# A change to a kernel

A Trainium2 kernel in raw Bass. Each change is traced through the code before it is run; then its result is given, and at the end why.

## The inputs

From the reference program:

~~~python
kernel_name = 'mk_rec_standalone_d1_rec_r8_6c65bb'
~~~

The reference program's inputs, by name, type and shape:

~~~text
r_dense_x: float32 [512, 13]
r_cat_idx: int32 [512, 26]
L0_rec_emb_table: float32 [26, 12500, 128]
L0_rec_Wd1: float32 [13, 512]
L0_rec_bd1: float32 [512]
L0_rec_Wd2: float32 [512, 256]
L0_rec_bd2: float32 [256]
L0_rec_Wdf: float32 [256, 128]
L0_rec_bdf: float32 [128]
L0_rec_Wt1: float32 [479, 1024]
L0_rec_bt1: float32 [1024]
L0_rec_Wt2: float32 [1024, 1024]
L0_rec_bt2: float32 [1024]
L0_rec_Wt3: float32 [1024, 512]
L0_rec_bt3: float32 [512]
L0_rec_Wt4: float32 [512, 256]
L0_rec_bt4: float32 [256]
L0_rec_Wo: float32 [256, 1]
L0_rec_bo: float32 [1]
~~~

## The kernel

This version passes the check below.

~~~python
import concourse.bass as bass
from concourse import mybir
from contextlib import ExitStack
F32 = mybir.dt.float32
F32R = mybir.dt.float32r
I32 = mybir.dt.int32
U32 = mybir.dt.uint32
ALU = mybir.AluOpType
ACT = mybir.ActivationFunctionType
P = 128
N_CAT, N_CONT, E, VOCAB = 26, 13, 128, 12500
BATCH = 512
TILES = BATCH // P
BOT = [N_CONT, 512, 256, E]
NZ = N_CAT + 1
HALF = NZ // 2
PAIRS = NZ * HALF
PAIR_CHUNKS = 3
IC = NZ // PAIR_CHUNKS
PC = IC * HALF
TOP = [PAIRS + E, 1024, 1024, 512, 256]
M1, M2, M3 = (n // P for n in TOP[1:4])
HALF2 = TOP[2] // 2
Q = 4
GROUPS = P // Q
NZE = NZ + NZ % 2
GRAM_M = 32 * (Q - 1) + NZE
ROUND = 4
ROUNDS = GROUPS // ROUND
ZG = 4
Z_GROUPS = [(f, min(ZG, N_CAT - f)) for f in range(0, N_CAT, ZG)]
NG = len(Z_GROUPS)
FEATURE_SLOTS = (1, 17)
GRAM_SLOTS = (20, 6 * M1 - 2)
SPLIT_LOADS = M1 + M2 // 2
COLS = {}
_at = 0
for _name, _n in (("bd1", 4), ("bd2", 2), ("bdf", 1), ("bt1", M1), ("bt2", M2), ("bt3", M3), ("bo", 1)):
    COLS[_name] = _at
    _at += _n
N_SMALL = _at
def at_least(engine, sem, n):
    if n > 0:
        engine.wait_ge(sem, n)
def build(nc, x_t, cat_idx, emb, small, rows4, wd1, wd2, wdf, wt1, wt2, wt3, wt4, out):
    ctx = ExitStack()
    with ctx:
        def sb(name, shape, dt=F32, where=ctx):
            return where.enter_context(nc.sbuf_tensor(name, shape, dt))
        def pb(name, shape, dt=F32):
            return ctx.enter_context(nc.psum_tensor(name, shape, dt))
        def sem(name):
            return ctx.enter_context(nc.semaphore(name))
        w1 = sb("w1", [P, PAIR_CHUNKS, TOP[1]])
        w2h = sb("w2h", [P, M1, TOP[2]], F32R)
        w3h = sb("w3h", [P, M2, TOP[3]], F32R)
        with ExitStack() as whole:
            w2 = sb("w2", [P, M1, TOP[2]], where=whole)
            w3 = sb("w3", [P, M2, TOP[3]], where=whole)
        w2l = sb("w2l", [P, M1, TOP[2]], F32R)
        w3l = sb("w3l", [P, M2, TOP[3]], F32R)
        w4 = sb("w4", [P, M3, TOP[4]])
        sm = sb("sm", [P, N_SMALL])
        b4_wo = sb("b4_wo", [P, 2, TOP[4]])
        rows = sb("rows", [P, N_CAT, E])
        zt = sb("zt", [P, GROUPS, 2, Q, 32], F32R)
        s_ij = sb("s_ij", [P, NZ, GROUPS])
        raw = sb("raw", [P, 2, HALF2])
        xt = sb("xt", [P, PAIR_CHUNKS, P])
        dense_t = sb("dense_t", [P, BATCH])
        pre = sb("pre", [P, M1, BATCH])
        ident = sb("ident", [P, P])
        row_of = sb("row_of", [P, TILES, N_CAT], I32)
        act = sb("act", [P, 4, P])
        a3 = sb("a3", [P, M3, P])
        logits = sb("logits", [P, TILES])
        probs = sb("probs", [P, TILES])
        table_warm = sb("table_warm", [P, 1])
        with ExitStack() as start:
            with ExitStack() as first:
                wdf_sb = sb("wdf_sb", [P, 2, BOT[3]], where=first)
                idx = sb("idx", [P, TILES, N_CAT], I32, where=first)
                idx_clip = sb("idx_clip", [P, TILES, N_CAT], I32, where=first)
                idx_neg = sb("idx_neg", [P, TILES, N_CAT], I32, where=first)
                base = sb("base", [P, TILES, N_CAT], I32, where=first)
            xb = sb("xb", [P, NZ + HALF, 32], where=start)
            xw = sb("xw", [P, HALF, 2, HALF], where=start)
            xp = sb("xp", [P, NZ, HALF], where=start)
            sb("gap", [P, 2 * M1 * P - 32 * (NZ + HALF) - 2 * HALF * HALF - PAIRS], where=start)
            w1d = sb("w1d", [P, TOP[1]], where=start)
            wd2_sb = sb("wd2_sb", [P, 4, BOT[2]], where=start)
        a1h = sb("a1h", [P, M1, P], F32R)
        a1l = sb("a1l", [P, M1, P], F32R)
        a2h = sb("a2h", [P, M2, P], F32R)
        a2l = sb("a2l", [P, M2, P], F32R)
        xc = act[:].rearrange("p a b -> p (a b)")[0:N_CONT, :]
        wd1_sb = a3[:].rearrange("p a b -> p (a b)")[0:N_CONT, :]
        h1 = pre[:, 0:4, :]
        h2 = pre[:, 4:6, :]
        z4 = s_ij[:].rearrange("p j g -> p (j g)")[:, 0:2 * TOP[4]].rearrange("p (h n) -> p h n", h=2)
        tp = pb("tp", [P, 2, 512])
        gp = pb("gp", [P, 4, 512])
        mp = pb("mp", [P, 2, 512])
        idx_in = sem("idx_in")
        bottom_in = sem("bottom_in")
        small_in = sem("small_in")
        wd2_in = sem("wd2_in")
        w1d_in = sem("w1d_in")
        w1_in = [sem(f"w1_in{c}") for c in range(PAIR_CHUNKS)]
        w4_in = sem("w4_in")
        rows4_in = sem("rows4_in")
        w_in = [sem(f"w_in{n}") for n in range(SPLIT_LOADS)]
        base_made = sem("base_made")
        ident_made = sem("ident_made")
        zeroed = sem("zeroed")
        idx_step = sem("idx_step")
        gathered = [sem(f"gathered{g}") for g in range(NG)]
        bot_ready = sem("bot_ready")
        bot_out = sem("bot_out")
        pre_ready = sem("pre_ready")
        pre_out = sem("pre_out")
        w_hi = sem("w_hi")
        w_lo = sem("w_lo")
        ft_ready = sem("ft_ready")
        zt_hi = sem("zt_hi")
        zt_lo = sem("zt_lo")
        gram_ready = sem("gram_ready")
        ex_half = sem("ex_half")
        ex_done = sem("ex_done")
        xb_ready = sem("xb_ready")
        xw_ready = sem("xw_ready")
        xp_ready = sem("xp_ready")
        pairs_ready = sem("pairs_ready")
        xt_ready = sem("xt_ready")
        l1_ready = sem("l1_ready")
        l1_out = sem("l1_out")
        a1_hi = sem("a1_hi")
        a2_hi = sem("a2_hi")
        a_lo = sem("a_lo")
        l2_ready = sem("l2_ready")
        l3_ready = sem("l3_ready")
        raw_ready = sem("raw_ready")
        turned = sem("turned")
        relu_act = sem("relu_act")
        relu_dve = sem("relu_dve")
        a3_ready = sem("a3_ready")
        l4_ready = sem("l4_ready")
        z4_ready = sem("z4_ready")
        logits_ready = sem("logits_ready")
        probs_ready = sem("probs_ready")
        out_done = sem("out_done")
        def bias(name, m):
            return sm[:, COLS[name] + m:COLS[name] + m + 1]
        def l1_bank(m):
            return gp[:, m % 5, 0:P] if m % 5 < 4 else mp[:, 0, 0:P]
        def gram_banks(t, r):
            return gp[:, 2 * (r % 2):2 * (r % 2) + 2, :] if t else tp[:, 0:2, :] if r % 3 == 2 else gp[:, 2 * (r % 3):2 * (r % 3) + 2, :]
        def blocks(a, t, r, q):
            n = 2 * Q * NZE
            pairs = gram_banks(t, r)[32 * q:32 * q + NZ, :, 0:2 * n].rearrange("p k (g c) -> p k g c", g=2)
            return pairs[:, :, :, NZE * (Q * a + q):NZE * (Q * a + q) + NZ]
        def sums(r, q):
            return s_ij[32 * q:32 * q + NZ, :, ROUND * r:ROUND * (r + 1)].rearrange("p j (k g) -> p k g j", k=2)
        def zt_features(part, g):
            f0, nf = Z_GROUPS[g]
            return zt[:, :, part, :, f0:f0 + nf].rearrange("p g q f -> p f q g")
        def transposed(g):
            nf = Z_GROUPS[g][1]
            return gp[:, g % 4, 0:nf * P].rearrange("p (f q g) -> p f q g", f=nf, q=Q)
        def zt_dense(part):
            return zt[:, :, part, :, N_CAT].rearrange("p g q -> p q g")
        def dense(t):
            return dense_t[:, t * P:(t + 1) * P].rearrange("p (q g) -> p q g", q=Q)
        def split_weights(n):
            if n < M1:
                return [w[:, n, :] for w in (w2, w2h, w2l)]
            k = 2 * (n - M1)
            return [w[:, k:k + 2, :].rearrange("p k n -> p (k n)") for w in (w3, w3h, w3l)]
        block = ctx.enter_context(nc.Block())
        @block.sync
        def _(sp):
            sp.dma_start(idx[:], cat_idx.rearrange("(t p) c -> p t c", p=P)).then_inc(idx_in, 16)
            sp.dma_start(wd1_sb[:], wd1).then_inc(bottom_in, 16)
            sp.dma_start(xc[:], x_t).then_inc(bottom_in, 16)
            sp.dma_start(sm[:], small).then_inc(small_in, 16)
            sp.dma_start(wd2_sb[:], wd2.rearrange("(k p) n -> p k n", p=P)).then_inc(wd2_in, 16)
            sp.dma_start(wdf_sb[:], wdf.rearrange("(k p) n -> p k n", p=P)).then_inc(wd2_in, 16)
            def load_to_split(n):
                dst = split_weights(n)[0]
                if n < M1:
                    src = wt2[n * P:(n + 1) * P, :]
                else:
                    k = 2 * (n - M1)
                    src = wt3[k * P:(k + 2) * P, :].rearrange("(k p) n -> p k n", p=P)
                    dst = dst.rearrange("p (k n) -> p k n", k=2)
                sp.dma_start(dst, src).then_inc(w_in[n], 16)
            load_to_split(0)
            sp.dma_start(w1d[:], wt1[PAIRS:PAIRS + E, :]).then_inc(w1d_in, 16)
            for n in range(1, M1):
                if n >= 3:
                    sp.wait_ge(w_in[n - 2], 16)
                load_to_split(n)
            for c in range(PAIR_CHUNKS):
                if c < 2:
                    sp.wait_ge(w_in[M1 - 2 + c], 16)
                else:
                    sp.wait_ge(w1_in[0], 16)
                sp.dma_start(w1[0:PC, c, :], wt1[c * PC:(c + 1) * PC, :]).then_inc(w1_in[c], 16)
            sp.wait_ge(gathered[NG - 1], 16 * Z_GROUPS[NG - 1][1])
            for n in range(M1, SPLIT_LOADS):
                load_to_split(n)
            sp.dma_start(w4[:], wt4.rearrange("(k p) n -> p k n", p=P)).then_inc(w4_in, 16)
            sp.dma_start(b4_wo[:].rearrange("p a n -> p (a n)"),
                         bass.AP(tensor=rows4.tensor, offset=rows4.offset, ap=[[0, P], [1, 2 * TOP[4]]])).then_inc(rows4_in, 16)
            for t in range(TILES):
                sp.wait_ge(probs_ready, t + 1)
                sp.dma_start(out[t * P:(t + 1) * P, :], probs[:, t:t + 1]).then_inc(out_done, 16)
            sp.wait_ge(out_done, 16 * TILES)
        @block.gpsimd
        def _(pool):
            pool.iota(base[:], pattern=[[0, TILES], [VOCAB, N_CAT]], base=0, channel_multiplier=0).then_inc(base_made, 1)
            pool.memset(ident[:], 0.0).then_inc(ident_made, 1)
            pool.wait_ge(ident_made, 1)
            pool.affine_select(out=ident[:], in_=ident[:], compare_op=ALU.not_equal, fill=1.0, base=0,
                               pattern=[[-1, P]], channel_multiplier=1).then_inc(ident_made, 1)
            pool.wait_ge(idx_step, 4)
            for t in range(TILES):
                for g, (f0, nf) in enumerate(Z_GROUPS):
                    if t >= 1:
                        pool.wait_ge(ft_ready, NG * (t - 1) + g + 1)
                    for f in range(f0, f0 + nf):
                        pool.indirect_dma_start(
                            out=rows[:, f, :], out_offset=None, in_=emb.rearrange("c v e -> (c v) e"),
                            in_offset=bass.IndirectOffsetOnAxis(ap=row_of[:, t, f:f + 1].bitcast(U32), axis=0),
                        ).then_inc(gathered[g], 16)
        @block.tensor
        def _(pe):
            def bottom():
                pe.wait_ge(bottom_in, 32)
                n = 0
                for m in range(4):
                    at_least(pe, bot_out, n - 1)
                    pe.matmul(mp[:, n % 2, :], wd1_sb[:, m * P:(m + 1) * P], xc[:], start=True, stop=True).then_inc(bot_ready, 1)
                    n += 1
                pe.wait_ge(wd2_in, 32)
                for m in range(2):
                    at_least(pe, bot_out, n - 1)
                    for k in range(4):
                        if m == 0:
                            pe.wait_ge(bot_out, k + 1)
                        last = pe.matmul(mp[:, n % 2, :], wd2_sb[:, k, m * P:(m + 1) * P], h1[:, k, :], start=(k == 0), stop=(k == 3))
                    last.then_inc(bot_ready, 1)
                    n += 1
                for k in range(2):
                    pe.wait_ge(bot_out, 4 + k + 1)
                    last = pe.matmul(mp[:, n % 2, :], wdf_sb[:, k, :], h2[:, k, :], start=(k == 0), stop=(k == 1))
                last.then_inc(bot_ready, 1)
            def dense_products(m):
                if m == 0:
                    pe.wait_ge(bot_out, 7)
                elif m >= 2:
                    pe.wait_ge(pre_out, m - 1)
                pe.matmul(mp[:, (m + 1) % 2, :], w1d[:, m * P:(m + 1) * P], dense_t[:], start=True, stop=True).then_inc(pre_ready, 1)
            def transpose_feature(t, f):
                g, n = f // ZG, f % ZG
                if n == 0:
                    pe.wait_ge(gathered[g], 16 * Z_GROUPS[g][1] * (t + 1))
                    if g >= 4:
                        pe.wait_ge(zt_lo, (1 + NG) * t + 1 + g - 3)
                    elif t >= 1:
                        pe.wait_ge(l1_out, M1 * (t - 1) + min(6 + g, M1))
                feature = pe.transpose(gp[:, g % 4, n * P:(n + 1) * P], rows[:, f, :], ident[:])
                if n == Z_GROUPS[g][1] - 1:
                    feature.then_inc(ft_ready, 1)
            def gram(t, g):
                r, k = g // ROUND, g % ROUND
                if g == 0:
                    pe.wait_ge(zt_lo, (1 + NG) * (t + 1))
                before = r - (2 if t else 3)
                if k == 0 and before >= 0:
                    pe.wait_ge(ex_done, ROUNDS * t + before + 1)
                n = 2 * Q * NZE
                last = pe.matmul(gram_banks(t, r)[0:GRAM_M, k // 2, n * (k % 2):n * (k % 2 + 1)],
                                 zt[:, g, 0, :, :].rearrange("p q f -> p (q f)")[:, 0:GRAM_M], zt[:, g, :, :, 0:NZE], start=True, stop=True)
                if k == ROUND - 1:
                    last.then_inc(gram_ready, 1)
            def transpose_pairs(t):
                pe.wait_ge(xp_ready, 2 * (t + 1))
                at_least(pe, relu_act, 4 * t)
                for c in range(PAIR_CHUNKS):
                    src = xp[:, IC * c:IC * (c + 1), :].rearrange("p i d -> p (i d)")
                    last = pe.transpose(tp[0:PC, 0, c * P:(c + 1) * P], src, ident[:])
                last.then_inc(pairs_ready, 1)
            def layer_1(t, m):
                if m == 0:
                    pe.wait_ge(xt_ready, t + 1)
                if m == 4 and t == 0:
                    pe.wait_ge(pre_out, M1)
                if m >= 5:
                    pe.wait_ge(l1_out, M1 * t + m - 4)
                for k in range(PAIR_CHUNKS):
                    last = pe.matmul(l1_bank(m), w1[0:PC, k, m * P:(m + 1) * P], xt[0:PC, k, :], start=(k == 0), stop=(k == PAIR_CHUNKS - 1))
                last.then_inc(l1_ready, 1)
            def product(o, ah, al, wh, wl, k, n, cols, between, lo=0):
                pe.matmul(o, ah[:, k, :], wh[:, k, cols], start=(k == 0), stop=False)
                between()
                pe.matmul(o, ah[:, k, :], wl[:, k, cols], start=False, stop=False)
                between()
                if lo > 0:
                    pe.wait_ge(a_lo, lo)
                last = pe.matmul(o, al[:, k, :], wh[:, k, cols], start=False, stop=(k == n - 1))
                if k < n - 1:
                    between()
                return last
            def turn(t, h):
                pe.wait_ge(raw_ready, 3 * t + h + 1)
                if h == 1:
                    pe.wait_ge(relu_act, 4 * t + 2)
                    pe.wait_ge(relu_dve, 4 * t + 2)
                for c in range(4):
                    o = tp[:, c // 2, (c % 2) * P:(c % 2 + 1) * P] if h < 2 else tp[:, 1, c * P:(c + 1) * P]
                    last = pe.transpose(o, raw[:, h % 2, c * P:(c + 1) * P], ident[:])
                last.then_inc(turned, 1)
            def layer_2(t):
                slot = [0]
                def next_steps():
                    for step, steps, (first, last) in ((transpose_feature, N_CAT, FEATURE_SLOTS), (gram, GROUPS, GRAM_SLOTS)):
                        n, slots = slot[0] - first, last - first
                        if 0 <= n < slots and t + 1 < TILES:
                            for s in range(n * steps // slots, (n + 1) * steps // slots):
                                step(t + 1, s)
                    slot[0] += 1
                if t == 0:
                    pe.wait_ge(w_lo, M1)
                for h in range(2):
                    if h == 0:
                        pe.wait_ge(l1_out, M1 * t + 5)
                    else:
                        at_least(pe, z4_ready, t)
                    for k in range(M1):
                        lo = 0
                        if h == 0 and k % 2 == 0:
                            pe.wait_ge(a1_hi, 4 * t + k // 2 + 1)
                            lo = 8 * t + k // 2 + 1
                        if h == 1 and k == 4:
                            turn(t, 0)
                        last = product(mp[:, h, :], a1h, a1l, w2h, w2l, k, M1, slice(h * HALF2, (h + 1) * HALF2), next_steps, lo)
                    last.then_inc(l2_ready, 1)
            def layer_3(t):
                if t == 0:
                    pe.wait_ge(w_lo, SPLIT_LOADS)
                for k in range(M2):
                    if k == 2:
                        turn(t, 1)
                    if k == 6 and t + 1 < TILES:
                        transpose_pairs(t + 1)
                    lo = 0
                    if k % 2 == 0:
                        pe.wait_ge(a2_hi, 4 * t + k // 2 + 1)
                        lo = 8 * t + 4 + k // 2 + 1
                    last = product(mp[:, 0, :], a2h, a2l, w3h, w3l, k, M2, slice(0, TOP[3]), lambda: None, lo)
                last.then_inc(l3_ready, 1)
            def layer_4(t):
                if t == 0:
                    pe.wait_ge(w4_in, 16)
                for k in range(M3):
                    pe.wait_ge(a3_ready, M3 * t + k + 1)
                    last = pe.matmul(mp[:, 1, 0:TOP[4]], a3[:, k, :], w4[:, k, :], start=(k == 0), stop=(k == M3 - 1))
                last.then_inc(l4_ready, 1)
            bottom()
            pe.wait_ge(ident_made, 2)
            pe.wait_ge(w1d_in, 16)
            for f in range(4 * ZG):
                transpose_feature(0, f)
            for m in range(4):
                dense_products(m)
            for g in range(4, NG):
                for f in range(g * ZG, g * ZG + Z_GROUPS[g][1]):
                    transpose_feature(0, f)
                if g < 6:
                    dense_products(g)
            for g in range(GROUPS):
                gram(0, g)
            for m in range(6, M1):
                dense_products(m)
            transpose_pairs(0)
            for c in range(PAIR_CHUNKS):
                pe.wait_ge(w1_in[c], 16)
            for t in range(TILES):
                for m in range(M1):
                    if t >= 1 and m == 2:
                        turn(t - 1, 2)
                    if t >= 1 and m == 5:
                        layer_4(t - 1)
                    layer_1(t, m)
                layer_2(t)
                layer_3(t)
            turn(TILES - 1, 2)
            layer_4(TILES - 1)
        @block.scalar
        def _(sc):
            def split_hi(n):
                weights, high, _ = split_weights(n)
                sc.wait_ge(w_in[n], 16)
                sc.copy(high, weights).then_inc(w_hi, 1)
            def bottom_out(n):
                name, m, dst = (("bd1", n, h1[:, n, :]) if n < 4 else ("bd2", n - 4, h2[:, n - 4, :]) if n < 6 else ("bdf", 0, dense_t[:]))
                sc.wait_ge(bot_ready, n + 1)
                sc.activation(dst, mp[:, n % 2, :], ACT.Relu, bias=bias(name, m)).then_inc(bot_out, 1)
            def dense_products_out(m):
                sc.wait_ge(pre_ready, m + 1)
                sc.activation(pre[:, m, :], mp[:, (m + 1) % 2, :], ACT.Identity, bias=bias("bt1", m)).then_inc(pre_out, 1)
            def dense_feature(t):
                sc.wait_ge(bot_out, 7)
                at_least(sc, gram_ready, ROUNDS * t)
                sc.copy(zt_dense(0), dense(t)).then_inc(zt_hi, 1)
            def features(t, g):
                sc.wait_ge(ft_ready, NG * t + g + 1)
                sc.copy(zt_features(0, g), transposed(g)).then_inc(zt_hi, 1)
            def gram(t, r):
                if r == 0:
                    at_least(sc, xb_ready, 2 * t)
                    at_least(sc, logits_ready, t - 1)
                sc.wait_ge(gram_ready, ROUNDS * t + r + 1)
                for q in range(Q):
                    sc.activation(sums(r, q), blocks(0, t, r, q), ACT.Copy, scale=0.5).then_inc(ex_half, 1)
            def wrap_columns(t):
                sc.wait_ge(xb_ready, 2 * t + 1)
                sc.copy(xw[:, :, 0, :], xb[:, NZ - HALF:NZ, NZ - HALF:NZ])
                sc.copy(xw[:, :, 1, :], xb[:, NZ - HALF:NZ, 0:HALF]).then_inc(xw_ready, 1)
            def relu_half(t, h):
                sc.wait_ge(turned, 3 * t + h + 1)
                sc.wait_ge(a_lo, 8 * t + 4 + 2 * h)
                for c in range(2):
                    sc.activation(act[:, c, :], tp[:, 0, c * P:(c + 1) * P], ACT.Relu, bias=bias("bt2", 4 * h + c)).then_inc(relu_act, 1)
            def half_2_hi(t, h, n):
                k = 4 * h + 2 * n
                sc.wait_ge((relu_act, relu_dve)[n], 4 * t + 2 * h + 2)
                sc.copy(a2h[:, k:k + 2, :], act[:, 2 * n:2 * n + 2, :]).then_inc(a2_hi, 1)
            def copy_sums(t, h, bank, ready, n):
                sc.wait_ge(ready, n)
                sc.copy(raw[:, h % 2, :], mp[:, bank, :]).then_inc(raw_ready, 1)
            def relu_3(t):
                sc.wait_ge(turned, 3 * t + 3)
                for c in range(M3):
                    sc.activation(a3[:, c, :], tp[:, 1, c * P:(c + 1) * P], ACT.Relu, bias=bias("bt3", c)).then_inc(a3_ready, 1)
            def sigmoid(t):
                sc.wait_ge(logits_ready, t + 1)
                sc.activation(probs[:, t:t + 1], logits[:, t:t + 1], ACT.Sigmoid, bias=bias("bo", 0)).then_inc(probs_ready, 1)
            sc.wait_ge(ident_made, 2)
            sc.activation(table_warm[:], ident[:, 0:1], ACT.Sigmoid)
            sc.wait_ge(small_in, 16)
            for n in range(4):
                bottom_out(n)
            split_hi(0)
            split_hi(1)
            bottom_out(4)
            split_hi(2)
            split_hi(3)
            bottom_out(5)
            split_hi(4)
            bottom_out(6)
            dense_feature(0)
            for g in range(4):
                features(0, g)
            split_hi(5)
            for m in range(4):
                dense_products_out(m)
                if m % 2:
                    split_hi(6 + m // 2)
            for g in range(4, NG):
                features(0, g)
                if g < 6:
                    dense_products_out(g)
            sc.wait_ge(zeroed, 1)
            for r in range(ROUNDS):
                gram(0, r)
            dense_products_out(6)
            wrap_columns(0)
            dense_products_out(7)
            for t in range(TILES):
                more = t + 1 < TILES
                for n in range(M1 // 2):
                    sc.wait_ge(l1_out, M1 * t + 2 * n + 2)
                    sc.activation(a1h[:, 2 * n:2 * n + 2, :], act[:, 2 * (n % 2):2 * (n % 2) + 2, :], ACT.Relu).then_inc(a1_hi, 1)
                    if t >= 1 and n == 0:
                        relu_3(t - 1)
                if more:
                    dense_feature(t + 1)
                if t >= 1:
                    sigmoid(t - 1)
                if more:
                    for g in range(NG):
                        features(t + 1, g)
                        if t == 0 and g < SPLIT_LOADS - M1:
                            split_hi(M1 + g)
                for r in range(ROUNDS):
                    if r == 1:
                        copy_sums(t, 0, 0, l2_ready, 2 * t + 1)
                    if r == 5:
                        relu_half(t, 0)
                    if r >= 6:
                        half_2_hi(t, 0, r - 6)
                    if more:
                        gram(t + 1, r)
                copy_sums(t, 1, 1, l2_ready, 2 * t + 2)
                relu_half(t, 1)
                half_2_hi(t, 1, 0)
                half_2_hi(t, 1, 1)
                if more:
                    wrap_columns(t + 1)
                copy_sums(t, 2, 0, l3_ready, t + 1)
            relu_3(TILES - 1)
            sigmoid(TILES - 1)
        @block.vector
        def _(ve):
            ve.wait_ge(idx_in, 16)
            ve.tensor_scalar(idx_clip[:], idx[:], float(-VOCAB), float(VOCAB - 1), ALU.max, ALU.min).then_inc(idx_step, 1)
            ve.wait_ge(idx_step, 1)
            ve.tensor_scalar(idx_neg[:], idx_clip[:], 0.0, float(VOCAB), ALU.is_lt, ALU.mult).then_inc(idx_step, 1)
            ve.wait_ge(idx_step, 2)
            ve.tensor_tensor(idx[:], idx_clip[:], idx_neg[:], ALU.add).then_inc(idx_step, 1)
            ve.wait_ge(idx_step, 3)
            ve.wait_ge(base_made, 1)
            ve.tensor_tensor(row_of[:], idx[:], base[:], ALU.add).then_inc(idx_step, 1)
            ve.memset(s_ij[:], 0.0).then_inc(zeroed, 1)
            ve.memset(zt[:, :, :, :, NZ:32].bitcast(F32), 0.0).then_inc(zeroed, 1)
            def split_lo(n):
                weights, high, low = split_weights(n)
                ve.wait_ge(w_hi, n + 1)
                ve.tensor_tensor(low, weights, high.bitcast(F32), ALU.subtract).then_inc(w_lo, 1)
            def dense_feature(t):
                ve.wait_ge(zt_hi, (1 + NG) * t + 1)
                ve.tensor_tensor(zt_dense(1), dense(t), zt_dense(0).bitcast(F32), ALU.subtract).then_inc(zt_lo, 1)
            def features(t, g):
                ve.wait_ge(zt_hi, (1 + NG) * t + g + 2)
                ve.tensor_tensor(zt_features(1, g), transposed(g), zt_features(0, g).bitcast(F32), ALU.subtract).then_inc(zt_lo, 1)
            def gram(t, r):
                ve.wait_ge(gram_ready, ROUNDS * t + r + 1)
                for q in range(Q):
                    ve.wait_ge(ex_half, Q * (ROUNDS * t + r) + q + 1)
                    last = ve.tensor_tensor(sums(r, q), sums(r, q), blocks(1, t, r, q), ALU.add)
                last.then_inc(ex_done, 1)
            def turn_rows(t):
                at_least(ve, l2_ready, 2 * t)
                ve.wait_ge(ex_done, ROUNDS * (t + 1))
                ve.transpose(xb[:, 0:NZ, :].rearrange("p j i -> p (j i)"), s_ij[:].rearrange("p j g -> p (j g)")).then_inc(xb_ready, 1)
            def gather_pairs(t):
                ve.transpose(xb[:, NZ:NZ + HALF, :].rearrange("p j i -> p (j i)"), s_ij[:, 0:HALF, :].rearrange("p j g -> p (j g)")).then_inc(xb_ready, 1)
                ve.wait_ge(xb_ready, 2 * (t + 1))
                def diagonals(x, at, n, row, step):
                    flat = x[:].rearrange("p a b -> p (a b)") if x is xb else x[:].rearrange("p a b c -> p (a b c)")
                    return bass.AP(tensor=flat.tensor, offset=flat.offset + at, ap=[list(flat.ap[0]), [row, n], [step, HALF]])
                n = NZ - HALF
                ve.tensor_tensor(xp[:, 0:n, :], diagonals(xb, 32, n, 33, 32), diagonals(xb, 1, n, 33, 1), ALU.add).then_inc(xp_ready, 1)
                ve.wait_ge(xw_ready, t + 1)
                ve.tensor_tensor(xp[:, n:NZ, :], diagonals(xb, 33 * n + 32, HALF, 33, 32), diagonals(xw, 1, HALF, 2 * HALF + 1, 1), ALU.add).then_inc(xp_ready, 1)
            def pairs_out(t):
                ve.wait_ge(pairs_ready, t + 1)
                ve.tensor_copy(xt[0:PC, :, :], tp[0:PC, 0, 0:PAIR_CHUNKS * P].rearrange("p (c b) -> p c b", c=PAIR_CHUNKS)).then_inc(xt_ready, 1)
            def layer_1_out(t, m):
                ve.wait_ge(l1_ready, M1 * t + m + 1)
                at_least(ve, a_lo, 8 * t + m // 2 - 1)
                ve.tensor_tensor(act[:, m % 4, :], l1_bank(m), pre[:, m, t * P:(t + 1) * P], ALU.add).then_inc(l1_out, 1)
            def layer_1_lo(t, n):
                ve.wait_ge(a1_hi, 4 * t + n + 1)
                ve.scalar_tensor_tensor(out=a1l[:, 2 * n:2 * n + 2, :], in0=act[:, 2 * (n % 2):2 * (n % 2) + 2, :], scalar=0.0,
                                        in1=a1h[:, 2 * n:2 * n + 2, :].bitcast(F32), op0=ALU.max, op1=ALU.subtract).then_inc(a_lo, 1)
            def relu_half(t, h):
                ve.wait_ge(turned, 3 * t + h + 1)
                ve.wait_ge(a_lo, 8 * t + 4 + 2 * h)
                for c in range(2):
                    ve.tensor_scalar(act[:, 2 + c, :], tp[:, 1, c * P:(c + 1) * P], bias("bt2", 4 * h + 2 + c), 0.0,
                                     ALU.add, ALU.max).then_inc(relu_dve, 1)
            def half_2_lo(t, h, n):
                k = 4 * h + 2 * n
                ve.wait_ge(a2_hi, 4 * t + 2 * h + n + 1)
                ve.tensor_tensor(a2l[:, k:k + 2, :], act[:, 2 * n:2 * n + 2, :], a2h[:, k:k + 2, :].bitcast(F32), ALU.subtract).then_inc(a_lo, 1)
            def last_layers(t):
                ve.wait_ge(l4_ready, t + 1)
                ve.tensor_tensor(z4[:, 0, :], mp[:, 1, 0:TOP[4]], b4_wo[:, 0, :], ALU.add).then_inc(z4_ready, 1)
                ve.wait_ge(z4_ready, t + 1)
                ve.scalar_tensor_tensor(out=z4[:, 1, :], in0=z4[:, 0, :], scalar=0.0, in1=b4_wo[:, 1, :], op0=ALU.max,
                                        op1=ALU.mult, accum_out=logits[:, t:t + 1]).then_inc(logits_ready, 1)
            for n in range(5):
                split_lo(n)
            dense_feature(0)
            for g in range(4):
                features(0, g)
            for n in range(5, M1):
                split_lo(n)
            for g in range(4, NG):
                features(0, g)
            for r in range(ROUNDS):
                gram(0, r)
            turn_rows(0)
            gather_pairs(0)
            ve.wait_ge(rows4_in, 16)
            for t in range(TILES):
                more = t + 1 < TILES
                pairs_out(t)
                layer_1_out(t, 0)
                layer_1_out(t, 1)
                for n in range(M1 // 2):
                    if n < M1 // 2 - 1:
                        layer_1_out(t, 2 * n + 2)
                        layer_1_out(t, 2 * n + 3)
                    layer_1_lo(t, n)
                    if t >= 1 and n == 1:
                        last_layers(t - 1)
                if more:
                    dense_feature(t + 1)
                    for g in range(NG):
                        features(t + 1, g)
                        if t == 0 and g < SPLIT_LOADS - M1:
                            split_lo(M1 + g)
                for r in range(ROUNDS):
                    if r == 5:
                        relu_half(t, 0)
                    if more:
                        gram(t + 1, r)
                    if r >= 6:
                        half_2_lo(t, 0, r - 6)
                if more:
                    turn_rows(t + 1)
                relu_half(t, 1)
                half_2_lo(t, 1, 0)
                half_2_lo(t, 1, 1)
                if more:
                    gather_pairs(t + 1)
            last_layers(TILES - 1)
def pair_rows():
    rows = []
    for i in range(NZ):
        for d in range(1, HALF + 1):
            lo, hi = sorted((i, (i + d) % NZ))
            rows.append(lo * (2 * NZ - lo - 1) // 2 + hi - lo - 1)
    return rows
def kernel(**inputs):
    import numpy as np
    import concourse.bacc as bacc
    from concourse.bass_utils import run_bass_kernel_spmd as run
    a = {k.replace("L0_rec_", ""): np.asarray(v) for k, v in inputs.items()}
    small = np.concatenate([np.broadcast_to(a[n], (P, 1)) if n == "bo" else a[n].reshape(-1, P).T for n in COLS], axis=1)
    order = pair_rows() + list(range(PAIRS, PAIRS + E))
    laid_out = {
        "x_t": a["r_dense_x"].T, "cat_idx": a["r_cat_idx"], "emb": a["emb_table"], "small": small,
        "rows4": np.concatenate([a["bt4"].reshape(1, -1), a["Wo"].reshape(1, -1)], axis=1), "wd1": a["Wd1"], "wd2": a["Wd2"], "wdf": a["Wdf"],
        "wt1": a["Wt1"][order], "wt2": a["Wt2"], "wt3": a["Wt3"], "wt4": a["Wt4"],
    }
    nc = bacc.Bacc("TRN2", target_bir_lowering=False, num_devices=1)
    arrays, args = {}, []
    for name, x in laid_out.items():
        x = np.ascontiguousarray(x)
        arrays[f"in_{name}"] = x
        args.append(nc.dram_tensor(f"in_{name}", x.shape, mybir.dt.from_np(x.dtype), kind="ExternalInput").ap())
    args.append(nc.dram_tensor("out_0", (BATCH, 1), F32, kind="ExternalOutput").ap())
    build(nc, *args)
    r = run(nc, [arrays], core_ids=[0])
    return r.results[0]["out_0"]
~~~

## The check

Each version is built for the chip and then run in the instruction-level simulator with its race detector on. The run must end, and the outputs must be finite and agree with the reference within bounds. A version can fail by a data race, a semaphore race, a deadlock, NaN or inf, wrong values, a read of memory that it has not written, or a refusal by the build. The simulator fills memory that was never written with NaN and refuses most reads of bytes that still belong to an earlier tile. The race detector takes semaphore waits and drains, with what follows from them, as order. Queue order serves between TensorE's matmuls and transposes, except in the row-tile case below; on another engine it does not order a compute instruction's write after an earlier compute instruction's read, whatever the distance. It also counts as data races, when nothing orders them, two engines on one PSUM bank and 32-partition quadrant, reads included; two matmuls from different row tiles of one tiling mode into one bank and quadrant; and two Pool instructions in which different Q7 cores both read or both write the same 16 partitions, the cores being counted from each operand's start partition. A wait on an engine's compute instruction covers its earlier compute instructions. Most reads of SBUF or PSUM bytes last written under another tensor's name are refused, padding included.

## Change 1, to the kernel above

~~~diff
--- before.py
+++ after.py
@@ -30,8 +30,8 @@
 ZG = 4
 Z_GROUPS = [(f, min(ZG, N_CAT - f)) for f in range(0, N_CAT, ZG)]
 NG = len(Z_GROUPS)
-FEATURE_SLOTS = (1, 17)
-GRAM_SLOTS = (20, 6 * M1 - 2)
+FEATURE_SLOTS = (1, 19)
+GRAM_SLOTS = (24, 6 * M1 - 2)
 SPLIT_LOADS = M1 + M2 // 2
 COLS = {}
 _at = 0
@@ -352,7 +352,7 @@
                 for k in range(M2):
                     if k == 2:
                         turn(t, 1)
-                    if k == 6 and t + 1 < TILES:
+                    if k == 7 and t + 1 < TILES:
                         transpose_pairs(t + 1)
                     lo = 0
                     if k % 2 == 0:
~~~

### Trace

1. The diff by hunk.
 - Hunk 1: FEATURE_SLOTS (1,17)→(1,19) and GRAM_SLOTS (20,46)→(24,46). This shifts where `transpose_feature(t+1, f)` (gp banks, `rows`, `ft_ready`) and `gram(t+1, g)` (gp banks, `zt`, `gram_ready`) fall inside `layer_2`.
 - Hunk 2: `transpose_pairs(t+1)` (reads `xp`, writes tp bank 0, increments `pairs_ready`) moves from before product k=6 to before product k=7 of `layer_3`.

2. Are all steps still issued? `product` calls `between` three times for k<7 and twice for k=7, so 23 calls per half and slots 0..45 in total. Features use 18 slots: n=0 gives range(0,1), n=9 gives range(13,14), n=17 gives range(24,26). Every f in 0..25 is issued once. Grams use 22 slots: n=0 gives range(0,1), n=11 gives range(16,17), n=21 (slot 45) gives range(30,32). All 32 are issued.

3. Can features stall PE in a cycle? Group g≥4 waits `zt_lo` at 7 further counts plus g-3, where 1+NG=8. ACT reaches `features(t+1, g)` after its four a1h copies, which need only `l1_out`. All of `layer_1` is issued before `layer_2`. `relu_3(t-1)` and `sigmoid(t-1)` need `turn(t-1,2)` and `layer_4(t-1)`, both issued at m=2 and m=5. The figure "7 further counts" above is wrong: the wait is (1+NG)(t+1)+1+g-3, so g=4 of tile 1 waits 10, the dense count plus group 0. That is exactly the last reader of gp bank 0. For g<4 the wait `min(6 + g, M1)` covers m=5, 6, 7 of the bank in use. No cycle and no bank overlap.

4. Does a gram now start before its operands or its banks are free? The last feature slot is 18 and the first gram slot is 24. `gram` at g==0 waits `zt_lo` (1+NG)*(t+1) for its own tile, so every hi and lo part exists and the DVE reads of gp have completed. For t≥1 the banks are gp 0-1 and gp 2-3 alternately, and k==0 of round r waits `ex_done` of round r-2.

5. Half 0 ends at slot 22, so no gram is issued before the first `l2_ready`. ACT at r=0 sits in `gram(t+1,0)` before `copy_sums(t,0,...)`. Does PE need that copy first? Half 1 begins with `z4_ready` t, given by `last_layers(t-1)`, which precedes DVE's features. Slots 24..26 then deliver grams 0..3 (n=2 gives range(2,4)), so round 0 finishes in half 1 with no need of `raw_ready`. ACT then copies the sums.

6. `turn(t,0)` comes at h=1, k=4, after slots 23..34. By then n=0..10 has issued grams 0..15, rounds 0..3. Round 3 needs `ex_done` of round 1; ACT has run rounds 0 and 1 with only `copy_sums` between, whose `l2_ready` is met. `turn(t,0)` waits `raw_ready` 3t+1, also met. ACT and DVE wait for `turned` at r=5, after round 4. Round 7's first gram needs round 5, which follows `relu_half(t,0)`; that needs `turned` 3t+1, already issued, and `a_lo` 8t+4, from layer 1. The cycle suspected here does not exist. For t=3 no steps are issued, and `more` is false on both consumers.

7. Hunk 2: at k=7 PE waits `xp_ready` 2(t+2) and `relu_act` 4(t+1). `gather_pairs(t+1)` follows `half_2_lo(t,1,1)`, which needs a2_hi 4t+4. ACT gives that, then runs `wrap_columns(t+1)`, and only afterwards waits `l3_ready`. None needs product 7, so PE proceeds. The `a2_hi` and `lo` waits at k=6 now come first and have the same producers.

8. Tp bank 0: the last readers after `turn(t,1)` are ACT's two `relu_act` activations, closed by 4(t+1). DVE reads bank 1 there, untouched by the transposes. The open product group is in mp bank 0, so a transpose in tp does not clear its written-bits; the Trainium skill's PSUM page limits that clearing to the output's bank and quadrants.

9. `xp` overlays a1l. DVE's writes follow `turn_rows`, which waits `l2_ready` 2(t+1). The next writes of a1l follow `pairs_ready`, `xt_ready`, `layer_1` and `a1_hi`, hence the transposes' reads. `turn(t,2)` writes tp bank 1 while `pairs_out(t+1)` reads bank 0, as separate banks.

10. Weighing: every moved access keeps its semaphores, and PE's order among users of each bank is unchanged in kind. The riskiest is the later `transpose_pairs` into tp bank 0, closed by `at_least(pe, relu_act, 4 * t)` and `pe.wait_ge(xp_ready, 2 * (t + 1))`. The forecast is a pass.

Verdict before the run: it passes the check (chance of passing: 95 in 100).

### Result

The version passed the check.

## Why change 1 passed

A near version deadlocked:

~~~text
DeadlockException: Deadlock detected!
simulate(): machine quiescent with 10 timeline(s) still parked — deadlock:
  Core 0: ACT waits for PE, PE waits for ACT.
  Core 0: ACT is stuck at I-1574 (Activation, kernel.py:426): gram_ready (Sem142) is 15 and must be >= 16. PE I-900 (Matmult, kernel.py:283) would add 1, but comes 125 instructions after I-742, where PE is stuck; 13 more instructions would add to it.
  Core 0: PE is stuck at I-742 (EventSemaphore, just before kernel.py:322): raw_ready (Sem157) is 1 and must be >= 2. ACT I-1579 (TensorCopy, kernel.py:442) would add 1, but comes 4 instructions after I-1574, where ACT is stuck; 10 more instructions would add to it.
[cut]
~~~

From that version to this one:

~~~diff
--- before.py
+++ after.py
@@ -31,6 +31,6 @@
 Z_GROUPS = [(f, min(ZG, N_CAT - f)) for f in range(0, N_CAT, ZG)]
 NG = len(Z_GROUPS)
-FEATURE_SLOTS = (1, 17)
-GRAM_SLOTS = (24, 6 * M1 - 1)
+FEATURE_SLOTS = (1, 19)
+GRAM_SLOTS = (24, 6 * M1 - 2)
 SPLIT_LOADS = M1 + M2 // 2
 COLS = {}
@@ -353,5 +353,5 @@
                     if k == 2:
                         turn(t, 1)
-                    if k == 6 and t + 1 < TILES:
+                    if k == 7 and t + 1 < TILES:
                         transpose_pairs(t + 1)
                     lo = 0
~~~

The easiest break is the upper end of the gram window. `product` calls `between()` three times for k=0..6 and twice for k=7, so 23 times per half and 46 per tile, slots 0 to 45. With `GRAM_SLOTS = (24, 6 * M1 - 2)` the exclusive end is 46: 22 slots, the last (slot 45) issuing `range(30, 32)`. All 32 grams are issued, and round 7 gives its `gram_ready`.

The near version ended at `6 * M1 - 1` = 47. That makes 23 slots, the last being slot 46, which never occurs. Slot 45 issues only gram 29; grams 30 and 31 vanish. Its message fits: ACT, in `gram(1, 7)`, has `gram_ready` 15 and needs 16, so it never reaches `copy_sums(0, 1, ...)`. PE, in `turn(0, 1)`, has `raw_ready` 1 and needs 2. The 14 increments still to come are seven each for tiles 2 and 3, behind PE's stop.

The deciding rule comes from the code: the window must end within the slots that `next_steps` reaches.

The start at 24 leaves rounds 0 to 3 issued before `turn(t, 0)`, enough for ACT's early copy. The later `transpose_pairs` keeps its waits on `xp_ready` and `relu_act`, whose producers need nothing from product 7.

On a chip. No chip run of this version is shown, and a pass in the simulator leaves that open.

The trace in hindsight. Step 2 decided it: it counted 23 calls per half, slots 0 to 45, and found all 32 grams issued, exactly the count the near version breaks. Step 3 first put the wait at "7 further counts"; each tile adds 8 to `zt_lo`, and group 4 of tile 1 waits for 10, as that step itself then states. The other numbers recount correctly. The pass settles the cycles doubted in steps 3, 5, 6 and 7 and, for the simulator, the ordering of tp bank 0 and of `xp` over `a1l` in steps 8 and 9. No step rested on left-out lines.

To carry over. When work is spread over numbered slots filled by a callback, count the callback's calls, the short last product included, and check that the window's exclusive end does not exceed that count, so that the final share is issued.
